# Dense-context loads and result stores moved from the sync engine's DMA queue to the scalar engine's; the sync loop keeps only the id loads

A Trainium2 kernel in raw Bass, reviewed for correctness before it was run.

## The reference

~~~python
import numpy as np
import jax
import jax.numpy as jnp
def _softmax(x, axis=-1):
    return jax.nn.softmax(x, axis=axis)
def _gelu(x):
    return jax.nn.gelu(x, approximate=True)
def _silu(x):
    return jax.nn.silu(x)
def _sigmoid(x):
    return jax.nn.sigmoid(x)
def _layernorm(x, axis=-1, eps=1e-05):
    m = jnp.mean(x, axis=axis, keepdims=True)
    v = jnp.var(x, axis=axis, keepdims=True)
    return (x - m) / jnp.sqrt(v + eps)
def _scatter_add(tgt, idx, src, axis=0):
    return tgt.at[idx].add(src)
def _segment_sum(src, seg, n):
    return jax.ops.segment_sum(src, seg, n)
kernel_name = 'mk_dlrm_tower_d1_rec_r8_db6373'
def setup_inputs(seed: int=0):
    np.random.seed(seed)
    _w = jnp.asarray
    def _rec_inputs():
        import jax
        import jax.numpy as jnp
        _tk = jax.random.key(seed)
        dense_ctx = jax.random.normal(jax.random.fold_in(_tk, 190), (2048, 16), jnp.float32)
        ids = jnp.stack([jax.random.randint(jax.random.fold_in(_tk, 200 + f), (2048,), 0, v, jnp.int32) for f, v in enumerate([1000, 12500, 1250, 1250, 12500, 125000, 125000, 125000, 12500, 1250, 1000, 12500, 12500, 12500, 125000, 125000, 1250, 125000, 12500, 12500, 12500, 12500, 1250, 1250, 1000, 12500, 12500, 1250, 1250, 12500, 1000, 12500, 12500, 12500, 1000, 12500, 1250, 1250, 1000, 1000])], axis=1)
        tbl_0 = 0.05 * jax.random.normal(jax.random.fold_in(_tk, 500 + 0), (1000, 32), jnp.float32)
        tbl_1 = 0.05 * jax.random.normal(jax.random.fold_in(_tk, 500 + 1), (12500, 32), jnp.float32)
        tbl_2 = 0.05 * jax.random.normal(jax.random.fold_in(_tk, 500 + 2), (1250, 32), jnp.float32)
        tbl_3 = 0.05 * jax.random.normal(jax.random.fold_in(_tk, 500 + 3), (1250, 32), jnp.float32)
        tbl_4 = 0.05 * jax.random.normal(jax.random.fold_in(_tk, 500 + 4), (12500, 32), jnp.float32)
        tbl_5 = 0.05 * jax.random.normal(jax.random.fold_in(_tk, 500 + 5), (125000, 32), jnp.float32)
        tbl_6 = 0.05 * jax.random.normal(jax.random.fold_in(_tk, 500 + 6), (125000, 32), jnp.float32)
        tbl_7 = 0.05 * jax.random.normal(jax.random.fold_in(_tk, 500 + 7), (125000, 32), jnp.float32)
        tbl_8 = 0.05 * jax.random.normal(jax.random.fold_in(_tk, 500 + 8), (12500, 32), jnp.float32)
        tbl_9 = 0.05 * jax.random.normal(jax.random.fold_in(_tk, 500 + 9), (1250, 32), jnp.float32)
        tbl_10 = 0.05 * jax.random.normal(jax.random.fold_in(_tk, 500 + 10), (1000, 32), jnp.float32)
        tbl_11 = 0.05 * jax.random.normal(jax.random.fold_in(_tk, 500 + 11), (12500, 32), jnp.float32)
        tbl_12 = 0.05 * jax.random.normal(jax.random.fold_in(_tk, 500 + 12), (12500, 32), jnp.float32)
        tbl_13 = 0.05 * jax.random.normal(jax.random.fold_in(_tk, 500 + 13), (12500, 32), jnp.float32)
        tbl_14 = 0.05 * jax.random.normal(jax.random.fold_in(_tk, 500 + 14), (125000, 32), jnp.float32)
        tbl_15 = 0.05 * jax.random.normal(jax.random.fold_in(_tk, 500 + 15), (125000, 32), jnp.float32)
        tbl_16 = 0.05 * jax.random.normal(jax.random.fold_in(_tk, 500 + 16), (1250, 32), jnp.float32)
        tbl_17 = 0.05 * jax.random.normal(jax.random.fold_in(_tk, 500 + 17), (125000, 32), jnp.float32)
        tbl_18 = 0.05 * jax.random.normal(jax.random.fold_in(_tk, 500 + 18), (12500, 32), jnp.float32)
        tbl_19 = 0.05 * jax.random.normal(jax.random.fold_in(_tk, 500 + 19), (12500, 32), jnp.float32)
        tbl_20 = 0.05 * jax.random.normal(jax.random.fold_in(_tk, 500 + 20), (12500, 32), jnp.float32)
        tbl_21 = 0.05 * jax.random.normal(jax.random.fold_in(_tk, 500 + 21), (12500, 32), jnp.float32)
        tbl_22 = 0.05 * jax.random.normal(jax.random.fold_in(_tk, 500 + 22), (1250, 32), jnp.float32)
        tbl_23 = 0.05 * jax.random.normal(jax.random.fold_in(_tk, 500 + 23), (1250, 32), jnp.float32)
        tbl_24 = 0.05 * jax.random.normal(jax.random.fold_in(_tk, 500 + 24), (1000, 32), jnp.float32)
        tbl_25 = 0.05 * jax.random.normal(jax.random.fold_in(_tk, 500 + 25), (12500, 32), jnp.float32)
        tbl_26 = 0.05 * jax.random.normal(jax.random.fold_in(_tk, 500 + 26), (12500, 32), jnp.float32)
        tbl_27 = 0.05 * jax.random.normal(jax.random.fold_in(_tk, 500 + 27), (1250, 32), jnp.float32)
        tbl_28 = 0.05 * jax.random.normal(jax.random.fold_in(_tk, 500 + 28), (1250, 32), jnp.float32)
        tbl_29 = 0.05 * jax.random.normal(jax.random.fold_in(_tk, 500 + 29), (12500, 32), jnp.float32)
        tbl_30 = 0.05 * jax.random.normal(jax.random.fold_in(_tk, 500 + 30), (1000, 32), jnp.float32)
        tbl_31 = 0.05 * jax.random.normal(jax.random.fold_in(_tk, 500 + 31), (12500, 32), jnp.float32)
        tbl_32 = 0.05 * jax.random.normal(jax.random.fold_in(_tk, 500 + 32), (12500, 32), jnp.float32)
        tbl_33 = 0.05 * jax.random.normal(jax.random.fold_in(_tk, 500 + 33), (12500, 32), jnp.float32)
        tbl_34 = 0.05 * jax.random.normal(jax.random.fold_in(_tk, 500 + 34), (1000, 32), jnp.float32)
        tbl_35 = 0.05 * jax.random.normal(jax.random.fold_in(_tk, 500 + 35), (12500, 32), jnp.float32)
        tbl_36 = 0.05 * jax.random.normal(jax.random.fold_in(_tk, 500 + 36), (1250, 32), jnp.float32)
        tbl_37 = 0.05 * jax.random.normal(jax.random.fold_in(_tk, 500 + 37), (1250, 32), jnp.float32)
        tbl_38 = 0.05 * jax.random.normal(jax.random.fold_in(_tk, 500 + 38), (1000, 32), jnp.float32)
        tbl_39 = 0.05 * jax.random.normal(jax.random.fold_in(_tk, 500 + 39), (1000, 32), jnp.float32)
        _rk = jax.random.fold_in(_tk, 7)
        W_top1 = 0.0354441 * jax.random.normal(jax.random.fold_in(_tk, 801), (796, 512), jnp.float32)
        W_top2 = 0.0441942 * jax.random.normal(jax.random.fold_in(_tk, 802), (512, 256), jnp.float32)
        W_top3 = 0.0625 * jax.random.normal(jax.random.fold_in(_tk, 803), (256, 1), jnp.float32)
        b_top1 = jnp.zeros((512,), jnp.float32)
        b_top2 = jnp.zeros((256,), jnp.float32)
        return (dense_ctx, ids, tbl_0, tbl_1, tbl_2, tbl_3, tbl_4, tbl_5, tbl_6, tbl_7, tbl_8, tbl_9, tbl_10, tbl_11, tbl_12, tbl_13, tbl_14, tbl_15, tbl_16, tbl_17, tbl_18, tbl_19, tbl_20, tbl_21, tbl_22, tbl_23, tbl_24, tbl_25, tbl_26, tbl_27, tbl_28, tbl_29, tbl_30, tbl_31, tbl_32, tbl_33, tbl_34, tbl_35, tbl_36, tbl_37, tbl_38, tbl_39, W_top1, b_top1, W_top2, b_top2, W_top3)
    dense_ctx, ids, tbl_0, tbl_1, tbl_2, tbl_3, tbl_4, tbl_5, tbl_6, tbl_7, tbl_8, tbl_9, tbl_10, tbl_11, tbl_12, tbl_13, tbl_14, tbl_15, tbl_16, tbl_17, tbl_18, tbl_19, tbl_20, tbl_21, tbl_22, tbl_23, tbl_24, tbl_25, tbl_26, tbl_27, tbl_28, tbl_29, tbl_30, tbl_31, tbl_32, tbl_33, tbl_34, tbl_35, tbl_36, tbl_37, tbl_38, tbl_39, W_top1, b_top1, W_top2, b_top2, W_top3 = _rec_inputs()
    def _L0_rec_setup():
        import jax, jax.numpy as jnp
        import numpy as np
        NUM_FIELDS = 40
        EMBED_DIM = 32
        BATCH = 512
        NUM_PAIRS = NUM_FIELDS * (NUM_FIELDS - 1) // 2
        key = jax.random.key(seed)
        k1, k2 = jax.random.split(key)
        inputs = jax.random.normal(k1, (BATCH, NUM_FIELDS, EMBED_DIM), dtype=jnp.float32)
        std = (2.0 / (EMBED_DIM + EMBED_DIM)) ** 0.5
        bilinear_matrices = jax.random.normal(k2, (NUM_PAIRS, EMBED_DIM, EMBED_DIM), dtype=jnp.float32) * std
        return {'inputs': inputs, 'bilinear_matrices': bilinear_matrices}
    _L0_rec_all = _L0_rec_setup()
    _L0_rec_in = {k: v for k, v in _L0_rec_all.items() if k in ('bilinear_matrices',)}
    del _L0_rec_all
    return {'dense_ctx': dense_ctx, 'ids': ids, 'tbl_0': tbl_0, 'tbl_1': tbl_1, 'tbl_2': tbl_2, 'tbl_3': tbl_3, 'tbl_4': tbl_4, 'tbl_5': tbl_5, 'tbl_6': tbl_6, 'tbl_7': tbl_7, 'tbl_8': tbl_8, 'tbl_9': tbl_9, 'tbl_10': tbl_10, 'tbl_11': tbl_11, 'tbl_12': tbl_12, 'tbl_13': tbl_13, 'tbl_14': tbl_14, 'tbl_15': tbl_15, 'tbl_16': tbl_16, 'tbl_17': tbl_17, 'tbl_18': tbl_18, 'tbl_19': tbl_19, 'tbl_20': tbl_20, 'tbl_21': tbl_21, 'tbl_22': tbl_22, 'tbl_23': tbl_23, 'tbl_24': tbl_24, 'tbl_25': tbl_25, 'tbl_26': tbl_26, 'tbl_27': tbl_27, 'tbl_28': tbl_28, 'tbl_29': tbl_29, 'tbl_30': tbl_30, 'tbl_31': tbl_31, 'tbl_32': tbl_32, 'tbl_33': tbl_33, 'tbl_34': tbl_34, 'tbl_35': tbl_35, 'tbl_36': tbl_36, 'tbl_37': tbl_37, 'tbl_38': tbl_38, 'tbl_39': tbl_39, 'W_top1': W_top1, 'b_top1': b_top1, 'W_top2': W_top2, 'b_top2': b_top2, 'W_top3': W_top3, 'L0_rec_bilinear_matrices': _L0_rec_in['bilinear_matrices']}
def reference(dense_ctx, ids, tbl_0, tbl_1, tbl_2, tbl_3, tbl_4, tbl_5, tbl_6, tbl_7, tbl_8, tbl_9, tbl_10, tbl_11, tbl_12, tbl_13, tbl_14, tbl_15, tbl_16, tbl_17, tbl_18, tbl_19, tbl_20, tbl_21, tbl_22, tbl_23, tbl_24, tbl_25, tbl_26, tbl_27, tbl_28, tbl_29, tbl_30, tbl_31, tbl_32, tbl_33, tbl_34, tbl_35, tbl_36, tbl_37, tbl_38, tbl_39, W_top1, b_top1, W_top2, b_top2, W_top3, L0_rec_bilinear_matrices):
    import jax
    import jax.numpy as jnp
    def _L0_rec_ref(inputs, bilinear_matrices):
        import jax, jax.numpy as jnp
        import numpy as np
        NUM_FIELDS = 40
        EMBED_DIM = 32
        BATCH = 512
        NUM_PAIRS = NUM_FIELDS * (NUM_FIELDS - 1) // 2
        num_fields = inputs.shape[1]
        iidx, jidx = jnp.triu_indices(num_fields, k=1)
        xi = inputs[:, iidx, :]
        xj = inputs[:, jidx, :]
        out = jnp.einsum('bpd,pde,bpe->bp', xi, bilinear_matrices, xj)
        return out
    e = jnp.stack([tbl_0[ids[:, 0]], tbl_1[ids[:, 1]], tbl_2[ids[:, 2]], tbl_3[ids[:, 3]], tbl_4[ids[:, 4]], tbl_5[ids[:, 5]], tbl_6[ids[:, 6]], tbl_7[ids[:, 7]], tbl_8[ids[:, 8]], tbl_9[ids[:, 9]], tbl_10[ids[:, 10]], tbl_11[ids[:, 11]], tbl_12[ids[:, 12]], tbl_13[ids[:, 13]], tbl_14[ids[:, 14]], tbl_15[ids[:, 15]], tbl_16[ids[:, 16]], tbl_17[ids[:, 17]], tbl_18[ids[:, 18]], tbl_19[ids[:, 19]], tbl_20[ids[:, 20]], tbl_21[ids[:, 21]], tbl_22[ids[:, 22]], tbl_23[ids[:, 23]], tbl_24[ids[:, 24]], tbl_25[ids[:, 25]], tbl_26[ids[:, 26]], tbl_27[ids[:, 27]], tbl_28[ids[:, 28]], tbl_29[ids[:, 29]], tbl_30[ids[:, 30]], tbl_31[ids[:, 31]], tbl_32[ids[:, 32]], tbl_33[ids[:, 33]], tbl_34[ids[:, 34]], tbl_35[ids[:, 35]], tbl_36[ids[:, 36]], tbl_37[ids[:, 37]], tbl_38[ids[:, 38]], tbl_39[ids[:, 39]]], axis=1)
    z = _L0_rec_ref(e, L0_rec_bilinear_matrices)
    z = z.reshape(z.shape[0], -1)
    h = jnp.concatenate([z, dense_ctx], axis=1)
    h = jnp.maximum(h @ W_top1 + b_top1, 0.0)
    h = jnp.maximum(h @ W_top2 + b_top2, 0.0)
    y = h @ W_top3
    return y
_drawn_inputs = setup_inputs
def setup_inputs(seed=0):
    import zlib
    import numpy as np
    out = dict(_drawn_inputs(seed))
    spreads = {'b_top1': (0.0, 0.1), 'b_top2': (0.0, 0.1)}
    factors = {'tbl_0': 3.629,
     'tbl_1': 3.32,
     'tbl_2': 3.452,
     'tbl_3': 3.023,
     'tbl_4': 3.279,
     'tbl_5': 3.19,
     'tbl_6': 3.509,
     'tbl_7': 3.327,
     'tbl_8': 3.081,
     'tbl_9': 2.975,
     'tbl_10': 3.212,
     'tbl_11': 3.587,
     'tbl_12': 3.003,
     'tbl_13': 3.224,
     'tbl_14': 3.284,
     'tbl_15': 3.447,
     'tbl_16': 3.212,
     'tbl_17': 3.227,
     'tbl_18': 3.57,
     'tbl_19': 3.265,
     'tbl_20': 3.078,
     'tbl_21': 3.327,
     'tbl_22': 3.225,
     'tbl_23': 2.947,
     'tbl_24': 3.389,
     'tbl_25': 3.482,
     'tbl_26': 3.159,
     'tbl_27': 3.455,
     'tbl_28': 3.283,
     'tbl_29': 3.203,
     'tbl_30': 3.255,
     'tbl_31': 3.001,
     'tbl_32': 3.357,
     'tbl_33': 3.225,
     'tbl_34': 3.27,
     'tbl_35': 3.161,
     'tbl_36': 3.48,
     'tbl_37': 3.331,
     'tbl_38': 3.479,
     'tbl_39': 3.096}
    for name, (base, spread) in spreads.items():
        noise = np.random.default_rng([zlib.crc32(name.encode()), seed]).standard_normal(out[name].shape)
        drawn = base * np.exp(spread * noise) if base else spread * noise
        out[name] = jnp.asarray(drawn.astype(out[name].dtype))
    for name, factor in factors.items():
        out[name] = (out[name] * factor).astype(out[name].dtype)
    return out
~~~

## The kernel before

This version passed the check below.

~~~python
import numpy as np
import concourse.bass as bass
import concourse.mybir as mybir
from contextlib import ExitStack
F32 = mybir.dt.float32
F32R = mybir.dt.float32r
I32 = mybir.dt.int32
ALU = mybir.AluOpType
ACT = mybir.ActivationFunctionType
P = 128
FIELDS, DIM = 40, 32
BATCH, DENSE = 2048, 16
H1, H2 = 512, 256
NB = 256
BLOCKS = BATCH // NB
SUB = NB // P
CF = P // DIM
CHUNKS = FIELDS // CF
PAIRS = FIELDS * (FIELDS - 1) // 2
CHUNK_OF_STEP = [CHUNKS - 1 - c for c in range(CHUNKS)]
UNITS = [(a, J) for a in CHUNK_OF_STEP for J in range(CHUNKS - 1, a - 1, -1)]
NU = len(UNITS)
FIRST_UNIT = [UNITS.index((a, CHUNKS - 1)) for a in CHUNK_OF_STEP]
UNITS_OF_STEP = [[k for k in range(NU) if UNITS[k][0] == a] for a in CHUNK_OF_STEP]
UPT = 8
ZT = (NU + UPT - 1) // UPT
DENSE_SLOT = UPT - 1
assert NU % UPT == UPT - 1 and DENSE == CF * CF
def slot_runs():
    runs = []
    for t in range(ZT):
        ks = range(t * UPT, min(NU, (t + 1) * UPT))
        for a in CHUNK_OF_STEP:
            js = [UNITS[k][1] for k in ks if UNITS[k][0] == a]
            if js:
                first = min(k for k in ks if UNITS[k][0] == a) - t * UPT
                runs.append((t, a, min(js), max(js), first))
    return runs
RUNS = slot_runs()
SLOT = {(a, J): slot + J - lo for _, a, lo, hi, slot in RUNS for J in range(lo, hi + 1)}
U_SLOTS, P_SLOTS = 2, 4
def rows_of(k):
    a, J = UNITS[k]
    return range(CF - 1) if a == J else range(CF)
def pair(i, j):
    return i * (FIELDS - 1) - i * (i - 1) // 2 + (j - i - 1)
def before(k, slots):
    n = 1
    while (k - n) % NU % slots != k % slots:
        n += 1
    return n
W_J0 = [CF * (i // CF) + (CF if i % CF == CF - 1 else 0) for i in range(FIELDS)]
W_AT, _n = [0] * FIELDS, 0
for _a in CHUNK_OF_STEP:
    for _i in range(CF * _a, CF * _a + CF):
        W_AT[_i] = _n
        _n += (FIELDS - W_J0[_i]) * DIM
W_COLS = _n
W_REGION = [(W_AT[CF * a], (W_AT[CF * a - CF] if a else W_COLS)) for a in CHUNK_OF_STEP]
PIECE = 1024
W_PIECES, _n = [], 0
for _lo, _hi in W_REGION:
    _xs = range(_lo, _hi, PIECE)
    W_PIECES.append([(_n + m, x, min(x + PIECE, _hi)) for m, x in enumerate(_xs)])
    _n += len(_xs)
W1_LOADS = []
for _t, _a, _lo, _hi, _slot in RUNS:
    for _i in range(CF * _a, CF * _a + CF):
        _j = max(CF * _lo, _i + 1)
        if _j < CF * _hi + CF:
            W1_LOADS.append((_t, DIM * (_i - CF * _a) + CF * _slot + _j - CF * _lo, pair(_i, _j), CF * _hi + CF - _j))
for _r in range(CF):
    W1_LOADS.append((ZT - 1, DIM * _r + CF * DENSE_SLOT, PAIRS + CF * _r, CF))
MLP_LOADS = len(W1_LOADS) + 4
COPY_FIRST = [0, 3, 6]
LAG = 2
TRANSPOSE_AFTER = [min(2, len(ks)) - 1 for ks in UNITS_OF_STEP]
MLP_PRODUCTS = H1 // P + H2 // P + 1
MLP_STEP = {0: [0, 1], 1: [2, 3], 2: [4, 5, 6]}
MLP_BEFORE = [0, 2, 4] + [MLP_PRODUCTS] * (CHUNKS - 3)
def dlrm_tower(nc, dense_ctx, ids, tables, W_top1, b_top1, W_top2, b_top2, W_top3, bil, out):
    with ExitStack() as ctx:
        def sb(name, shape, dt=F32):
            return ctx.enter_context(nc.sbuf_tensor(name, shape, dt))
        def ps(name, shape):
            return ctx.enter_context(nc.psum_tensor(name, shape, F32))
        def sem(name):
            return ctx.enter_context(nc.semaphore(name))
        idx = sb("idx", [P, 2, SUB, FIELDS // 2], I32)
        rows = sb("rows", [P, CHUNKS, SUB, CF, DIM])
        hilo = sb("hilo", [P, SUB, CF, 4, DIM], F32R)
        x_stack = sb("x_stack", [P, 2, CF, NB], F32R)
        x_T = sb("x_T", [P, CHUNKS, NB])
        W = sb("W", [P, W_COLS], F32R)
        W_signed_hi = sb("W_signed_hi", [P, 2, PIECE], F32R)
        prod = sb("prod", [P, P_SLOTS, CF, NB])
        z = sb("z", [P, ZT, NB])
        W1 = sb("W1", [P, ZT, H1])
        W2 = sb("W2", [P, H1 // P, H2])
        W3 = sb("W3", [P, H2 // P])
        b1 = sb("b1", [P, H1 // P])
        b2 = sb("b2", [P, H2 // P])
        h1 = sb("h1", [P, H1 // P, NB])
        h2 = sb("h2", [P, H2 // P, NB])
        y = sb("y", [1, NB])
        dense = sb("dense", [P, SUB, CF, DIM])
        ident = sb("ident", [P, P])
        select = sb("select", [P, 2 * DIM - CF])
        w_keep = sb("w_keep", [P, 1])
        w_sign = sb("w_sign", [P, 1])
        W_copy = nc.dram_tensor("W_copy", (PAIRS, DIM, DIM), F32).ap()
        U = ps("U", [P, U_SLOTS, CF, NB])
        bank_a = ps("bank_a", [P, 2, NB])
        bank_b = ps("bank_b", [P, 2, NB])
        bank_c = ps("bank_c", [P, 2, NB])
        bank_z = ps("bank_z", [P, 2, NB])
        ids_loaded = [sem("ids_loaded_early"), sem("ids_loaded_late")]
        zeroed, constants = sem("zeroed"), sem("constants")
        ident_made = sem("ident_made")
        gathered = [sem(f"gathered{c}") for c in range(CHUNKS)]
        hi_made, lo_made, hilo_made = sem("hi_made"), sem("lo_made"), sem("hilo_made")
        a_full, b_full, c_full = sem("a_full"), sem("b_full"), sem("c_full")
        a_kept, b_kept, c_kept = sem("a_kept"), sem("b_kept"), sem("c_kept")
        W_copied = [sem(f"W_copied{n}") for n in range(len(COPY_FIRST))]
        W_raw = [sem(f"W_raw{c}") for c in range(CHUNKS)]
        W_spread = [sem(f"W_spread{c}") for c in range(CHUNKS)]
        W_hi_made, W_split = sem("W_hi_made"), sem("W_split")
        mlp_loaded = sem("mlp_loaded")
        U_made, multiplied, summed = sem("U_made"), sem("multiplied"), sem("summed")
        z_kept = sem("z_kept")
        mlp_full, mlp_kept = sem("mlp_full"), sem("mlp_kept")
        y_stored = sem("y_stored")
        dense_loaded = sem("dense_loaded")
        pool_passed, sp_passed = sem("pool_passed"), sem("sp_passed")
        block = ctx.enter_context(nc.Block())
        def blocks(eng, one_block):
            one_block(0)
            with eng.Fori(1, BLOCKS - 1) as o:
                one_block(o)
            one_block(BLOCKS - 1)
        def first(o):
            return isinstance(o, int) and o == 0
        def next_chunk(o, c):
            if isinstance(o, int) and o == BLOCKS - 1 and c == CHUNKS - 1:
                return None
            return (c + 1) % CHUNKS, o * CHUNKS + c + 1
        def units_through(c):
            return UNITS_OF_STEP[c][-1] + 1
        def mlp_uses(o, c):
            return 0 if first(o) else (o - 1) * MLP_PRODUCTS + MLP_BEFORE[c]
        @block.sync
        def _(sp):
            def load_ids(o, half):
                f0 = (1 - half) * (FIELDS // 2)
                sp.dma_start(idx[:, half], ids[bass.ds(o * NB, NB), f0:f0 + FIELDS // 2].rearrange(
                    "(t p) f -> p t f", p=P)).then_inc(ids_loaded[half], 16)
            load_ids(0, 0)
            load_ids(0, 1)
            def copy_W(part):
                ends = [CF * (CHUNK_OF_STEP[c] + 1) for c in COPY_FIRST] + [0]
                lo, hi = pair(ends[part + 1], ends[part + 1] + 1), min(PAIRS, pair(ends[part], ends[part] + 1))
                sp.dma_start(W_copy[lo:hi], bil[lo:hi]).then_inc(W_copied[part], 16)
            def load_W(c):
                if c in COPY_FIRST:
                    sp.wait_ge(W_copied[COPY_FIRST.index(c)], 16)
                for i in range(CF * CHUNK_OF_STEP[c], CF * CHUNK_OF_STEP[c] + CF):
                    n = FIELDS - 1 - i
                    if n:
                        at = W_AT[i] + (i + 1 - W_J0[i]) * DIM
                        sp.dma_start(W[0:DIM, at:at + n * DIM].bitcast(F32).rearrange("d (j e) -> d j e", e=DIM),
                                     W_copy[pair(i, i + 1):pair(i, i + 1) + n].rearrange("j d e -> d j e")
                                     ).then_inc(W_raw[c], 16)
            def spread_W(c):
                sp.wait_ge(W_raw[c], 16 * (CF if c else CF - 1))
                lo, hi = W_REGION[c]
                for g in range(1, 4):
                    sp.dma_start(W[g * DIM:(g + 1) * DIM, lo:hi].bitcast(F32),
                                 W[0:DIM, lo:hi].bitcast(F32)).then_inc(W_spread[c], 16)
            def load_dense(o):
                for t in range(SUB):
                    sp.dma_start(dense[:, t, :, CF * DENSE_SLOT:],
                                 dense_ctx[bass.ds(o * NB + t * P, P), :].rearrange("p (r s) -> p r s", s=CF)
                                 ).then_inc(dense_loaded, 16)
            for part in range(len(COPY_FIRST)):
                copy_W(part)
            load_W(0)
            load_W(1)
            sp.wait_ge(zeroed, 1)
            for c in range(CHUNKS):
                spread_W(c)
                if c + 2 < CHUNKS:
                    load_W(c + 2)
                if c == 0:
                    load_dense(0)
            for t, row, at, n in W1_LOADS:
                sp.dma_start(W1[row:row + n, t, :], W_top1[at:at + n, :]).then_inc(mlp_loaded, 16)
            sp.dma_start(W2[:], W_top2.rearrange("(m p) n -> p m n", p=P)).then_inc(mlp_loaded, 16)
            with nc.allow_non_contiguous_dma(reason="biases and output column, a few values"):
                sp.dma_start(W3[:], W_top3.rearrange("(m p) o -> p (m o)", p=P)).then_inc(mlp_loaded, 16)
                sp.dma_start(b1[:], b_top1.rearrange("(m p) -> p m", p=P)).then_inc(mlp_loaded, 16)
                sp.dma_start(b2[:], b_top2.rearrange("(m p) -> p m", p=P)).then_inc(mlp_loaded, 16)
            def settle(sp):
                sp.sem_inc(sp_passed, 1)
            def store_y(o):
                sp.wait_ge(mlp_kept, o * MLP_PRODUCTS + MLP_PRODUCTS)
                settle(sp)
                sp.dma_start(out[bass.ds(o * NB, NB), :].rearrange("n o -> o n"), y[0:1, :]).then_inc(y_stored, 16)
            with sp.Fori(1, BLOCKS) as o:
                for half, c in ((0, CHUNKS // 2 - 1), (1, CHUNKS - 1)):
                    sp.wait_ge(gathered[c], o * (16 * SUB * CF))
                    settle(sp)
                    load_ids(o, half)
                sp.wait_ge(summed, o * NU)
                settle(sp)
                load_dense(o)
                store_y(o - 1)
            store_y(BLOCKS - 1)
            sp.wait_ge(y_stored, 16 * BLOCKS)
        @block.gpsimd
        def _(pool):
            nc.gpsimd.memset(ident[:], 0.0).then_inc(ident_made, 1)
            pool.wait_ge(ident_made, 1)
            nc.gpsimd.affine_select(out=ident[:], in_=ident[:], compare_op=ALU.not_equal, fill=1.0, base=0,
                                    pattern=[[-1, P]], channel_multiplier=1).then_inc(ident_made, 1)
            def gather_block(o):
                for c in range(CHUNKS):
                    if not first(o):
                        pool.wait_ge(c_full, (o - 1) * CHUNKS + c + 1)
                    if c % (CHUNKS // 2) == 0:
                        pool.wait_ge(ids_loaded[c // (CHUNKS // 2)], o * 16 + 16)
                    pool.sem_inc(pool_passed, 1)
                    half = c // (CHUNKS // 2)
                    for f in range(CF):
                        field = CF * CHUNK_OF_STEP[c] + f
                        for t in range(SUB):
                            nc.gpsimd.indirect_dma_start(
                                out=rows[:, c, t, f, :], out_offset=None, in_=tables[field][:, :],
                                in_offset=bass.IndirectOffsetOnAxis(
                                    ap=idx[:, half, t, field % (FIELDS // 2):field % (FIELDS // 2) + 1], axis=0),
                            ).then_inc(gathered[c], 16)
            gather_block(0)
            with pool.Fori(1, BLOCKS) as o:
                gather_block(o)
        @block.scalar
        def _(act):
            hilo_tf = hilo[:].rearrange("p t f g d -> p (t f) g d")
            def split_hi(o, c, n):
                act.wait_ge(gathered[c], o * (16 * SUB * CF) + 16 * SUB * CF)
                if not (first(o) and c == 0):
                    act.wait_ge(c_full, n)
                r = rows[:, c].rearrange("p t f d -> p (t f) d").unsqueeze(2).to_broadcast([P, SUB * CF, 2, DIM])
                nc.scalar.activation(hilo_tf[:, :, 0:2, :], r, ACT.Copy).then_inc(hi_made, 1)
                act.wait_ge(lo_made, n + 1)
                nc.scalar.activation(hilo_tf[:, :, 3, :], hilo_tf[:, :, 2, :].bitcast(F32), ACT.Copy
                                     ).then_inc(hilo_made, 1)
            def keep_chunk(o, c, n):
                if not (first(o) and c < 2):
                    act.wait_ge(U_made, (o * NU + units_through(c - 2)) if c >= 2 else
                                (o - 1) * NU + units_through(CHUNKS + c - 2))
                act.wait_ge(a_full, n + 1)
                nc.scalar.activation(x_stack[:, c % 2, 0:2, :], bank_a[:], ACT.Copy).then_inc(a_kept, 1)
                act.wait_ge(b_full, n + 1)
                nc.scalar.activation(x_stack[:, c % 2, 2:4, :], bank_b[:], ACT.Copy).then_inc(b_kept, 1)
                act.wait_ge(c_full, n + 1)
                if not first(o):
                    act.wait_ge(multiplied, (o - 1) * NU + UNITS.index((0, CHUNK_OF_STEP[c])) + 1)
                nc.scalar.activation(x_T[:, CHUNK_OF_STEP[c], :], bank_c[:, 0, :], ACT.Copy).then_inc(c_kept, 1)
            def split_W(c):
                act.wait_ge(W_spread[c], 48)
                for q, lo, hi in W_PIECES[c]:
                    if q >= 2:
                        act.wait_ge(W_split, q - 1)
                    nc.scalar.activation(W_signed_hi[:, q % 2, 0:hi - lo], W[:, lo:hi].bitcast(F32),
                                         ACT.Identity, scale=w_sign[:, 0:1]).then_inc(W_hi_made, 1)
            def keep_z(o, t):
                act.wait_ge(summed, o * NU + min(NU, t * UPT + UPT))
                if t == 0 and not first(o):
                    act.wait_ge(mlp_full, (o - 1) * MLP_PRODUCTS + H1 // P)
                nc.scalar.activation(z[:, t, :], bank_z[:, 0, :], ACT.Copy).then_inc(z_kept, 1)
            def mlp(o, c):
                act.wait_ge(mlp_loaded, 16 * MLP_LOADS)
                for j in MLP_STEP[c]:
                    bank = (bank_a, bank_b)[j % 2]
                    act.wait_ge(mlp_full, o * MLP_PRODUCTS + j + 1)
                    if j < H1 // P:
                        done = nc.scalar.activation(h1[:, j, :], bank[:, 0, :], ACT.Relu, bias=b1[:, j:j + 1])
                    elif j < MLP_PRODUCTS - 1:
                        m = j - H1 // P
                        done = nc.scalar.activation(h2[:, m, :], bank[:, 0, :], ACT.Relu, bias=b2[:, m:m + 1])
                    else:
                        if not first(o):
                            act.wait_ge(y_stored, o * 16)
                        done = nc.scalar.activation(y[0:1, :], bank_c[0:1, 0, :], ACT.Copy)
                    done.then_inc(mlp_kept, 1)
            def one_block(o):
                for c in range(CHUNKS):
                    nxt = next_chunk(o, c)
                    no = o if c + 1 < CHUNKS else o + 1
                    if nxt:
                        split_hi(no, *nxt)
                    if first(o):
                        split_W(c)
                    for u, k in enumerate(UNITS_OF_STEP[c]):
                        if k >= LAG and (k - LAG) % UPT == UPT - 1:
                            keep_z(o, (k - LAG) // UPT)
                        if nxt and u == TRANSPOSE_AFTER[c]:
                            keep_chunk(no, *nxt)
                    if c == CHUNKS - 1:
                        keep_z(o, ZT - 1)
                    if c in MLP_STEP and not first(o):
                        mlp(o - 1, c)
            act.wait_ge(constants, 1)
            split_hi(0, 0, 0)
            keep_chunk(0, 0, 0)
            blocks(act, one_block)
            for c in MLP_STEP:
                mlp(BLOCKS - 1, c)
        @block.vector
        def _(dve):
            nc.vector.memset(w_keep[:], 0.0)
            nc.vector.memset(w_sign[:], 1.0)
            for i in range(FIELDS):
                if W_J0[i] <= i:
                    nc.vector.memset(W[0:DIM, W_AT[i]:W_AT[i] + (i + 1 - W_J0[i]) * DIM].bitcast(F32), 0.0)
            nc.vector.memset(select[:], 0.0)
            nc.vector.memset(dense[:], 0.0)
            nc.vector.memset(W1[:], 0.0).then_inc(zeroed, 1)
            dve.wait_ge(zeroed, 1)
            for g in (1, 3):
                nc.vector.memset(w_keep[g * DIM:(g + 1) * DIM, :], 1.0)
                nc.vector.memset(w_sign[g * DIM:(g + 1) * DIM, :], -1.0)
            for s in range(CF):
                at = CF * (UPT - 1) + s
                last = nc.vector.memset(select[s * DIM:(s + 1) * DIM, at:at + 1], 1.0)
            last.then_inc(constants, 1)
            dve.wait_ge(constants, 1)
            def split_lo(n):
                c = n[0]
                dve.wait_ge(hi_made, n[1] + 1)
                hilo_tf = hilo[:].rearrange("p t f g d -> p (t f) g d")
                nc.vector.tensor_tensor(hilo_tf[:, :, 2, :], rows[:, c].rearrange("p t f d -> p (t f) d"),
                                        hilo_tf[:, :, 0, :].bitcast(F32), ALU.subtract).then_inc(lo_made, 1)
            def split_W(c):
                for q, lo, hi in W_PIECES[c]:
                    dve.wait_ge(W_hi_made, q + 1)
                    nc.vector.scalar_tensor_tensor(out=W[:, lo:hi], in0=W[:, lo:hi].bitcast(F32),
                                                   scalar=w_keep[:, 0:1],
                                                   in1=W_signed_hi[:, q % 2, 0:hi - lo].bitcast(F32),
                                                   op0=ALU.mult, op1=ALU.add).then_inc(W_split, 1)
            def multiply(o, c, k):
                a, J = UNITS[k]
                R = len(rows_of(k))
                g = o * NU + k
                if J == a:
                    dve.wait_ge(c_kept, o * CHUNKS + c + 1)
                dve.wait_ge(U_made, g + 1)
                if not (first(o) and k < P_SLOTS):
                    dve.wait_ge(summed, g - before(k, P_SLOTS) + 1)
                nc.vector.tensor_tensor(prod[:, k % P_SLOTS, 0:R, :], U[:, k % U_SLOTS, 0:R, :],
                                        x_T[:, J, :].unsqueeze(1).to_broadcast([P, R, NB]),
                                        ALU.mult).then_inc(multiplied, 1)
            def one_block(o):
                for c in range(CHUNKS):
                    nxt = next_chunk(o, c)
                    if nxt:
                        split_lo(nxt)
                    if first(o):
                        split_W(c)
                    for k in UNITS_OF_STEP[c]:
                        multiply(o, c, k)
            split_lo((0, 0))
            blocks(dve, one_block)
        @block.tensor
        def _(pe):
            def transpose_chunk(o, c, n, mlp_before):
                pe.wait_ge(hilo_made, n + 1)
                if not (isinstance(mlp_before, int) and mlp_before == 0):
                    pe.wait_ge(mlp_kept, mlp_before)
                started = not (first(o) and c == 0)
                for bank, full, kept, f0 in ((bank_a, a_full, a_kept, 0), (bank_b, b_full, b_kept, 2)):
                    if started:
                        pe.wait_ge(kept, n)
                    for f in range(2):
                        for t in range(SUB):
                            last = nc.tensor.transpose(
                                bank[:, f, t * P:(t + 1) * P],
                                hilo[:, t, f0 + f].bitcast(F32).rearrange("p g d -> p (g d)"), ident[:])
                    last.then_inc(full, 1)
                if started:
                    pe.wait_ge(c_kept, n)
                for t in range(SUB):
                    last = nc.tensor.transpose(bank_c[:, 0, t * P:(t + 1) * P],
                                               rows[:, c, t].rearrange("p f d -> p (f d)"), ident[:])
                last.then_inc(c_full, 1)
            def project(o, c, k):
                a, J = UNITS[k]
                if k == UNITS_OF_STEP[c][0]:
                    pe.wait_ge(b_kept, o * CHUNKS + c + 1)
                    if first(o):
                        pe.wait_ge(W_split, W_PIECES[c][-1][0] + 1)
                if not (first(o) and k < U_SLOTS):
                    pe.wait_ge(multiplied, o * NU + k - before(k, U_SLOTS) + 1)
                for r in rows_of(k):
                    at = W_AT[CF * a + r] + (CF * J - W_J0[CF * a + r]) * DIM
                    last = nc.tensor.matmul(U[:, k % U_SLOTS, r, :], W[:, at:at + P], x_stack[:, c % 2, r, :],
                                            start=True, stop=True, skip_group_check=True)
                last.then_inc(U_made, 1)
            def sum_up(o, k):
                t = k // UPT
                ks = [q for q in range(t * UPT, min(NU, t * UPT + UPT))]
                if k % UPT == 0 and not (first(o) and k == 0):
                    pe.wait_ge(z_kept, o * ZT + t)
                pe.wait_ge(multiplied, o * NU + k + 1)
                slot = SLOT[UNITS[k]]
                sel = select[:, CF * (UPT - 1 - slot):CF * (UPT - 1 - slot) + DIM]
                for r in rows_of(k):
                    users = [q for q in ks if r in rows_of(q)]
                    last = nc.tensor.matmul(bank_z[r * DIM:(r + 1) * DIM, 0, :], sel, prod[:, k % P_SLOTS, r, :],
                                            start=(k == users[0]), stop=(k == users[-1] and t < ZT - 1),
                                            skip_group_check=True)
                if k == NU - 1:
                    pe.wait_ge(dense_loaded, o * (16 * SUB) + 16 * SUB)
                    for r in range(CF):
                        for h in range(SUB):
                            last = nc.tensor.matmul(bank_z[r * DIM:(r + 1) * DIM, 0, h * P:(h + 1) * P],
                                                    dense[:, h, r, :], ident[:], start=False, stop=True,
                                                    skip_group_check=True)
                last.then_inc(summed, 1)
            def mlp(o, c, chunks):
                pe.wait_ge(mlp_loaded, 16 * MLP_LOADS)
                for j in MLP_STEP[c]:
                    if j == 0:
                        pe.wait_ge(z_kept, o * ZT + ZT)
                    bank, kept = ((bank_a, a_kept), (bank_b, b_kept))[j % 2]
                    if j < H1 // P:
                        m, tiles, w, x, res = j, ZT, W1, z, bank[:, 0, :]
                    elif j < MLP_PRODUCTS - 1:
                        m, tiles, w, x, res = j - H1 // P, H1 // P, W2, h1, bank[:, 0, :]
                    else:
                        m, tiles, w, x, res = 0, H2 // P, W3, h2, bank_c[0:1, 0, :]
                        kept = c_kept
                    pe.wait_ge(kept, chunks)
                    if j in (H1 // P, MLP_PRODUCTS - 1):
                        pe.wait_ge(mlp_kept, o * MLP_PRODUCTS + j)
                    elif j >= 2:
                        pe.wait_ge(mlp_kept, o * MLP_PRODUCTS + j - 1)
                    for t in range(tiles):
                        lhsT = w[:, t:t + 1] if w is W3 else w[:, t, m * P:(m + 1) * P]
                        last = nc.tensor.matmul(res, lhsT, x[:, t, :], start=(t == 0), stop=(t == tiles - 1))
                    last.then_inc(mlp_full, 1)
            def one_block(o):
                for c in range(CHUNKS):
                    nxt = next_chunk(o, c)
                    no = o if c + 1 < CHUNKS else o + 1
                    for u, k in enumerate(UNITS_OF_STEP[c]):
                        project(o, c, k)
                        if k >= LAG:
                            sum_up(o, k - LAG)
                        if nxt and u == TRANSPOSE_AFTER[c]:
                            transpose_chunk(no, *nxt, mlp_uses(o, c))
                    if c == CHUNKS - 1:
                        for k in range(NU - LAG, NU):
                            sum_up(o, k)
                    if c in MLP_STEP and not first(o):
                        mlp(o - 1, c, o * CHUNKS + c + 2)
            pe.wait_ge(ident_made, 2)
            pe.wait_ge(constants, 1)
            transpose_chunk(0, 0, 0, 0)
            blocks(pe, one_block)
            for c in MLP_STEP:
                mlp(BLOCKS - 1, c, BLOCKS * CHUNKS)
def kernel(**inputs):
    import concourse.bacc as bacc
    from concourse.bass_utils import run_bass_kernel_spmd
    nc = bacc.Bacc("TRN2", target_bir_lowering=False, num_devices=1)
    arrays, args = {}, {}
    for name, value in inputs.items():
        a = np.ascontiguousarray(value)
        arrays["in_" + name] = a
        args[name] = nc.dram_tensor("in_" + name, a.shape, mybir.dt.from_np(a.dtype), kind="ExternalInput").ap()
    out = nc.dram_tensor("out_y", (BATCH, 1), F32, kind="ExternalOutput").ap()
    dlrm_tower(nc, args["dense_ctx"], args["ids"], [args[f"tbl_{f}"] for f in range(FIELDS)], args["W_top1"],
               args["b_top1"], args["W_top2"], args["b_top2"], args["W_top3"], args["L0_rec_bilinear_matrices"], out)
    r = run_bass_kernel_spmd(nc, [arrays], core_ids=[0])
    return r.results[0]["out_y"]
~~~

## The change

The sync engine's loop used to issue id loads, dense loads and result stores in one order, so the id load for a later block sat behind waits for the summing and for the MLP. This version gives the dense loads and `y` stores to the scalar engine. That engine already waits for `summed` before the last z copy of a block, and it produces `y` itself. The sync loop then waits only for the gathers, so ids and gathers can run further ahead.

~~~diff
--- before.py
+++ after.py
@@ -175,13 +175,8 @@
                 lo, hi = W_REGION[c]
                 for g in range(1, 4):
                     sp.dma_start(W[g * DIM:(g + 1) * DIM, lo:hi].bitcast(F32),
                                  W[0:DIM, lo:hi].bitcast(F32)).then_inc(W_spread[c], 16)
-            def load_dense(o):
-                for t in range(SUB):
-                    sp.dma_start(dense[:, t, :, CF * DENSE_SLOT:],
-                                 dense_ctx[bass.ds(o * NB + t * P, P), :].rearrange("p (r s) -> p r s", s=CF)
-                                 ).then_inc(dense_loaded, 16)
             for part in range(len(COPY_FIRST)):
                 copy_W(part)
             load_W(0)
             load_W(1)
@@ -189,34 +184,20 @@
             for c in range(CHUNKS):
                 spread_W(c)
                 if c + 2 < CHUNKS:
                     load_W(c + 2)
-                if c == 0:
-                    load_dense(0)
             for t, row, at, n in W1_LOADS:
                 sp.dma_start(W1[row:row + n, t, :], W_top1[at:at + n, :]).then_inc(mlp_loaded, 16)
             sp.dma_start(W2[:], W_top2.rearrange("(m p) n -> p m n", p=P)).then_inc(mlp_loaded, 16)
             with nc.allow_non_contiguous_dma(reason="biases and output column, a few values"):
                 sp.dma_start(W3[:], W_top3.rearrange("(m p) o -> p (m o)", p=P)).then_inc(mlp_loaded, 16)
                 sp.dma_start(b1[:], b_top1.rearrange("(m p) -> p m", p=P)).then_inc(mlp_loaded, 16)
                 sp.dma_start(b2[:], b_top2.rearrange("(m p) -> p m", p=P)).then_inc(mlp_loaded, 16)
-            def settle(sp):
-                sp.sem_inc(sp_passed, 1)
-            def store_y(o):
-                sp.wait_ge(mlp_kept, o * MLP_PRODUCTS + MLP_PRODUCTS)
-                settle(sp)
-                sp.dma_start(out[bass.ds(o * NB, NB), :].rearrange("n o -> o n"), y[0:1, :]).then_inc(y_stored, 16)
             with sp.Fori(1, BLOCKS) as o:
                 for half, c in ((0, CHUNKS // 2 - 1), (1, CHUNKS - 1)):
                     sp.wait_ge(gathered[c], o * (16 * SUB * CF))
-                    settle(sp)
+                    sp.sem_inc(sp_passed, 1)
                     load_ids(o, half)
-                sp.wait_ge(summed, o * NU)
-                settle(sp)
-                load_dense(o)
-                store_y(o - 1)
-            store_y(BLOCKS - 1)
-            sp.wait_ge(y_stored, 16 * BLOCKS)
         @block.gpsimd
         def _(pool):
             nc.gpsimd.memset(ident[:], 0.0).then_inc(ident_made, 1)
             pool.wait_ge(ident_made, 1)
@@ -291,8 +272,17 @@
                         if not first(o):
                             act.wait_ge(y_stored, o * 16)
                         done = nc.scalar.activation(y[0:1, :], bank_c[0:1, 0, :], ACT.Copy)
                     done.then_inc(mlp_kept, 1)
+                if c == max(MLP_STEP):
+                    act.wait_ge(mlp_kept, o * MLP_PRODUCTS + MLP_PRODUCTS)
+                    act.dma_start(out[bass.ds(o * NB, NB), :].rearrange("n o -> o n"), y[0:1, :]
+                                  ).then_inc(y_stored, 16)
+            def load_dense(o):
+                for t in range(SUB):
+                    act.dma_start(dense[:, t, :, CF * DENSE_SLOT:],
+                                  dense_ctx[bass.ds(o * NB + t * P, P), :].rearrange("p (r s) -> p r s", s=CF)
+                                  ).then_inc(dense_loaded, 16)
             def one_block(o):
                 for c in range(CHUNKS):
                     nxt = next_chunk(o, c)
                     no = o if c + 1 < CHUNKS else o + 1
@@ -306,16 +296,20 @@
                         if nxt and u == TRANSPOSE_AFTER[c]:
                             keep_chunk(no, *nxt)
                     if c == CHUNKS - 1:
                         keep_z(o, ZT - 1)
+                        if nxt:
+                            load_dense(o + 1)
                     if c in MLP_STEP and not first(o):
                         mlp(o - 1, c)
             act.wait_ge(constants, 1)
+            load_dense(0)
             split_hi(0, 0, 0)
             keep_chunk(0, 0, 0)
             blocks(act, one_block)
             for c in MLP_STEP:
                 mlp(BLOCKS - 1, c)
+            act.wait_ge(y_stored, 16 * BLOCKS)
         @block.vector
         def _(dve):
             nc.vector.memset(w_keep[:], 0.0)
             nc.vector.memset(w_sign[:], 1.0)
~~~

## The check

The check is the build for the chip, then a run in the instruction-level simulator with its race detector on. The run must end, and the outputs must be finite and agree with the reference within bounds. The ways it can end:

A. it passes
B. a data race: two accesses to the same memory (SBUF, PSUM or DRAM) that nothing orders, a PSUM bank conflict among them
C. a semaphore race: a wait that different increments can meet, or an increment or clear that is not ordered with a wait and can change what the wait sees
D. deadlock or hang: instructions wait on each other for ever, whether the build finds the cycle, the simulator stops, or the run times out
E. NaN or inf turns up in an output or on the way
F. wrong values: finite, but they differ from the reference by more than the check allows
G. a read of memory that was never written or still holds another tile's data, or an access out of bounds
H. the build refuses the kernel: no space, an operand or instruction that the hardware rules do not allow, or a check of the builder such as low-precision accumulation
I. the chip stops the program with an error

## The review, before the run

**`dense`, write after read.** PE reads `dense` in the last `sum_up` of a block. The final dense matmul carries that block's last `summed` increment.
- `load_dense(o + 1)` now follows `keep_z(o, ZT - 1)`. With NU = 55, UPT = 8 and ZT = 7, that call waits for `o * 55 + min(55, 56)`, which is all 55 of block o.
- The wait sits before the activation and the DMAs come later on the same engine. The PSUM Trainium skill page says a sequencer instruction follows the dispatch of earlier engine instructions, not their completion. Dispatch after the wait is enough here, because the DMA does not need the z copy to be finished.

**`dense`, read after write.** Eight loads are issued: block 0 before the main code, blocks 1 to 7 from blocks 0 to 6. `nxt` is None only at the last step of block 7. Each load adds 2 × 16, and PE waits for `o * 32 + 32`. The next pair of increments follows PE's wait through `summed`, so no wait can be met by the wrong load.

**First dense load.** DVE clears `dense` before the memset that increments `zeroed`, waits for `zeroed`, and later increments `constants`. ACT waits for `constants` before `load_dense(0)`.

**`y`.** The activation increments `mlp_kept`, the seventh of the block.
- `act.wait_ge(mlp_kept, o * MLP_PRODUCTS + MLP_PRODUCTS)` waits for exactly that completion before the DMA reads `y`. The same-engine wait is needed and present.
- The next write waits for `y_stored` at `o * 16`: 0 in the first loop trip, 96 for block 6, 112 for block 7. The final wait is 128 after eight stores.
- ACT waits only on its own earlier work, so no cycle arises.

**Sync loop with fewer waits.** The old end-of-trip waits also held back the next id load, so anything that leaned on them is exposed.
- `idx[:, 0]` is refilled after `gathered[4]`, with chunks 0 to 3 covered only by Pool queue order. The old trip o = 1 had exactly that protection. So did `idx[:, 1]` against chunks 5 to 8 in every trip, and that version passed.
- Block o's increments of `gathered[4]` and `gathered[9]` follow Pool's waits on `ids_loaded[0]` and `ids_loaded[1]`. Those loads are issued after SP's own waits on `gathered`, so increments cannot overtake a wait.
- `rows` is still protected by `c_full`.

**Indices.** In the loop o runs from 1 to 6. The last dense row read is 7·256 + 128 + 127 = 2047. `out` uses (o − 1)·256, as the old store did. `dense` still starts zeroed, with only the last four columns overwritten. Shapes and dtypes are unchanged, and ACT may issue plain hardware-generated DMAs.

**Deadlock.** PE needs `dense_loaded` for block o + 1 at the end of that block, while ACT issues the load at the end of block o. ACT's wait for `summed` there is the one `keep_z` already had. `y_stored` is waited for one block after its store.

**Numerics.** The arithmetic is untouched.

**Least trust.** The `y` store follows its register-valued wait directly, while the old code put `sp.sem_inc(sp_passed, 1)` between such a wait and the DMA. The id loads keep that step.
- Static loads such as `spread_W` already run straight after a wait, so data ordering by an adjacent wait is accepted.
- For `y_stored`, the earlier wait on that semaphore is on ACT itself, several instructions before the DMA, so its increment is ordered by program order too.
- For `dense_loaded`, the activation of `keep_z` stands between the wait and the DMAs.
- What stays open is whether builder or race detector treats a register-valued wait next to a dynamic DMA differently.

Chances: A 74%, B 9%, C 7%, D 3%, E 0.5%, F 1%, G 0.5%, H 4%, I 1%.

Forecast: A.

## The result

The version passed the check.

## Which parts matter

Each of these was run through the same check:

- the change without its part at lines 179 to 183 (from `def load_dense(o):`) of the kernel before: passed the check

## Why

The change moves two kinds of DMA to another issuing engine. Each still has a wait that covers its memory, and each count still matches its trips.

**Rewriting `dense`.** PE reads `dense` for block o in the last `sum_up`, whose final dense matmul carries `last.then_inc(summed, 1)`. On ACT, `keep_z(o, ZT - 1)` comes first in code order. It waits for `o * NU + min(NU, t * UPT + UPT)`, which is o·55 + 55, that is, every unit of block o. `load_dense(o + 1)` comes after it on the same engine, so the new rows cannot land under PE's reads. Had the load been placed before that `keep_z`, nothing would have ordered it after the dense matmuls (not run).

**Reading `dense`.** There are eight loads: block 0 up front, then one at the end of each of blocks 0 to 6, because `if nxt:` is false only in block 7. Each adds 32, and PE waits for `o * (16 * SUB) + 16 * SUB`, the full count for that block. The next 32 cannot start before PE has passed that wait, because they follow `summed`. No wait can therefore be met by another block's increments.

**First load.** DVE clears `dense` before the memset that raises `zeroed`, waits for `zeroed`, and later raises `constants`. ACT's `act.wait_ge(constants, 1)` stands before `load_dense(0)`. With the two lines swapped, the DMA and the memset would be unordered (not run).

**`y`.** The activation that writes `y` raises `mlp_kept` to o·7 + 7, and `act.wait_ge(mlp_kept, o * MLP_PRODUCTS + MLP_PRODUCTS)` stands between it and the store. The wait is needed although both are on ACT: by the PSUM page of the Trainium skill, a sequencer instruction follows only the dispatch of earlier engine instructions. The next write of `y` waits for `y_stored` at `o * 16`. Eight stores give 128, and the closing wait asks for 128.

**Looser id loads.** This is the place where real ordering was given up.
- In the old kernel, from trip o = 2 on, SP had passed `store_y(o - 2)` before reloading `idx[:, 0]`. ACT writes that `y` in step 2 of block o − 1, after `split_hi` had waited for chunks 0 to 3 of that block. Those gathers were therefore covered by semaphores.
- Now only `gathered[4]` is waited for, and chunks 0 to 3 rest on Pool's issue order. The old kernel already relied on this in trip 1, and for `idx[:, 1]` in every trip. The run accepts it in every trip.
- The semaphores themselves stay safe. Block o cannot raise `gathered[4]` or `gathered[9]` before SP has passed its wait on it, because Pool first needs the ids loaded after that wait.

**No cycle.** ACT's wait for `summed` is the one `keep_z` already made. Its waits on `mlp_kept` and `y_stored` are on its own earlier activation and stores.

**What the evidence does not settle.** The one run with a part left out keeps an uncalled `load_dense` in the sync code. It issues nothing, so its pass says nothing about ordering. No run shows which of the waits above the simulator would miss. Dropping `sem_inc(sp_passed, 1)` before the `y` store did no harm here. Whether the id loads still need it was not run. No timing is shown, so the gain is unknown.

## On a chip

The refill of `idx[:, 0]` waits only for the gathers of chunk 4, while the gathers of chunks 0 to 3 have no wait of their own there and are covered through that wait, as earlier DMAs of the same Pool queue; the DMA page says that queue order does not order DMAs and that completion semaphores do. If Pool reads the indices while it builds descriptors, and builds them in issue order, which fits that page's account of software descriptor generation but is not stated there for indices, this is harmless; nothing shown measures it on a chip.

## The review in hindsight

The forecast was right. The deciding steps were counting `keep_z(o, ZT - 1)` to all 55 units before `load_dense(o + 1)`, and finding the wait on `mlp_kept` between the activation and the store. The check that increments of `gathered[4]` and `gathered[9]` cannot overtake SP's waits closed the semaphore side of the id loads.

One argument is thinner than it looks. For `idx[:, 0]` the review says "The old trip o = 1 had exactly that protection". That is true, but it does not say that trips 2 to 7 used to have more: `store_y(o - 2)` stood behind ACT's waits for chunks 0 to 3 of block o − 1. The review did name the removed waits as the exposure, and its precedent of `idx[:, 1]` in every trip carries the conclusion.

The place it trusted least, a register-valued wait directly before the `y` store, turned out to be accepted.

## What to carry to other kernels

When DMAs move from one engine's program to another, count again for each buffer which wait now stands before its rewrite, and for each semaphore whether the next increments can come before an older wait is passed. Look also at the DMAs that stay behind: waits that left the loop may have protected their buffers indirectly. An engine that stores its own result by DMA still needs a wait on the completion of the instruction that wrote it, or an explicit drain, because a sequencer instruction follows dispatch, not completion.
